# A change to a kernel

A Trainium2 kernel in raw Bass. Each change is traced through the code before it is run; then its result is given, and at the end why.

## The inputs

The reference program's inputs, by name, type and shape:

~~~text
x: float32 [4, 64, 128, 128]
L0_conv_w_qkv: float32 [128, 64]
L0_conv_gamma1: float32 [128]
L0_conv_beta1: float32 [128]
L0_conv_pos_relative: float32 [16, 255]
L0_conv_gate_qr: float32 [1]
L0_conv_gate_kr: float32 [1]
L0_conv_gate_v_pos: float32 [1]
L0_conv_gate_v: float32 [1]
L0_conv_gamma_att: float32 [24]
L0_conv_beta_att: float32 [24]
L0_conv_gamma_v: float32 [16]
L0_conv_beta_v: float32 [16]
L1_conv_weight: float32 [64, 64, 3, 3]
L1_conv_pg_weight: float32 [27, 64, 3, 3]
L1_conv_pg_bias: float32 [27]
L2_conv_weight_loc: float32 [64, 64, 3, 3]
L2_conv_weight_L: float32 [64, 64, 9, 9]
L2_conv_bias_loc: float32 [64]
L2_conv_bias_ro: float32 [64]
L2_conv_eps_w: float32 [64, 64, 9]
L2_conv_eps_b: float32 [64]
L3_conv_W1: float32 [64, 64]
L3_conv_b1: float32 [64]
L3_conv_W2: float32 [576, 64]
L3_conv_b2: float32 [576]
L3_conv_alpha: float32 []
~~~

## The kernel

This version passes the check below. Parts that the changes do not touch are left out, as marked.

~~~python
import concourse.bass as bass
from concourse import mybir
from contextlib import ExitStack
import numpy as np
F32 = mybir.dt.float32
BF16 = mybir.dt.bfloat16
I32 = mybir.dt.int32
ALU = mybir.AluOpType
ACT = mybir.ActivationFunctionType
AX = mybir.AxisListType
B, C, H, W = 4, 64, 128, 128
HW = H * W
# ... lines 13 to 20 left out
PW = 130
# ... lines 22 to 24 left out
class Steps:
    def __init__(self, eng, sem, start=0):
        self.eng, self.sem, self.start, self.n = eng, sem, start, 0
    def add(self, ins):
        ins.then_inc(self.sem, 1)
        self.n += 1
    def wait(self):
        self.eng.wait_ge(self.sem, self.start + self.n)
    def run(self, ins):
        self.add(ins)
        self.wait()
# ... lines 36 to 38 left out
    def sem(self, name):
        self.count += 1
        self.of_layer.append(self.nc.alloc_semaphore(f"{name}_{self.count}"))
        return self.of_layer[-1]
    def layer_done(self):
        self.nc.all_engine_barrier()
        self.nc.clear_and_free_semaphores(self.of_layer)
        self.nc.all_engine_barrier()
        self.of_layer = []
    def settled(self, eng):
        eng.wait_ge(self.loaded, self.loads)
    def sb(self, name, shape, dt=F32):
        return self.ctx.enter_context(self.nc.sbuf_tensor(name, shape, dt))
# ... lines 52 to 54 left out
    env.loads = 16 * len(const_dram)
# ... lines 56 to 63 left out
    here, stated, link = env.sem("half_loaded0"), env.sem("half_stated"), env.sem("stats_chain")
# ... lines 65 to 92 left out
    moments, summed, var_ready, rooted, link = (env.sem(n) for n in ("gn_moments", "gn_summed", "gn_var", "gn_root", "gn_chain"))
# ... lines 94 to 98 left out
        mean, var = env.mv[:, :, 0], env.mv[:, :, 1]
# ... lines 100 to 129 left out
    normed, projected, rectified, stated, link, rooted = (
        env.sem(n) for n in ("x_normed", "qkv_projected", "qkv_rectified", "qkv_stated", "qkv_chain", "qkv_root"))
    kept = env.sem("stats_kept")
# ... lines 133 to 200 left out
def attention_stats(env, x, posrev, v_dram):
# ... lines 202 to 206 left out
        env.sem(n) for n in ("pos_loaded", "pos_grams", "pos_kept", "bc_made", "bc_kept", "ones_set"))
    staged, projected, evacuated, affine, grammed, used, v_scaled, v_stored, link, plink = (
        env.sem(n) for n in ("group_staged", "group_projected", "group_evacuated", "qk_affine", "grammed", "grams_used",
                             "v_affine", "v_stored", "grams_chain", "v_chain"))
    v_ready = env.sem("v_evacuated")
    v_stored1 = env.sem("v_stored1")
    with ExitStack() as m:
        sb = lambda n, s, d=F32: m.enter_context(nc.sbuf_tensor(n, s, d))
# ... lines 215 to 218 left out
        pt = sb("as_pt", [128, 8, HEADS, 128])
# ... lines 220 to 225 left out
        py = m.enter_context(nc.psum_tensor("as_py", [128, 2, 512], F32))
        pg = m.enter_context(nc.psum_tensor("as_pg", [128, 2, 512], F32))
        pb = m.enter_context(nc.psum_tensor("as_pb", [128, 2, 512], F32))
# ... lines 229 to 235 left out
            def load_image(b):
                sp.dma_start(xi[:, b % 2, :, :].rearrange("c h w -> c (h w)"), x[b].rearrange("c h w -> c (h w)")
                             ).then_inc(img[b % 2], 16)
# ... lines 239 to 391 left out
def attention_scales(env):
    nc = env.nc
    summed, var_ready, rooted, const_ready, const_made, link = (
        env.sem(n) for n in ("mom_summed", "att_var", "att_root", "att_const", "att_const_bc", "att_chain"))
    count = float(B * W * H * H)
    with ExitStack() as m:
        t = m.enter_context(nc.sbuf_tensor("sc_t", [128, 8, 3], F32))
        ps = m.enter_context(nc.psum_tensor("sc_p", [128, 512], F32))
# ... lines 400 to 445 left out
def split_qk(env, x, y1, y2):
    nc = env.nc
    N = 8 * H
# ... lines 449 to 451 left out
        env.sem(n) for n in ("sp_staged", "sp_projected", "sp_rectified", "sp_scaled", "sp_high", "sp_rest", "sp_middle", "sp_low"))
    stored = [env.sem("parts_stored0"), env.sem("parts_stored1")]
    with ExitStack() as m:
        sb = lambda n, s, d=F32: m.enter_context(nc.sbuf_tensor(n, s, d))
# ... lines 456 to 461 left out
        ps = m.enter_context(nc.psum_tensor("sp_ps", [128, 2, N], F32))
# ... lines 463 to 465 left out
            def load_image(b):
                sp.dma_start(xi[:, b % 2, :, :].rearrange("c h w -> c (h w)"), x[b].rearrange("c h w -> c (h w)")
                             ).then_inc(img[b % 2], 16)
# ... lines 469 to 546 left out
def attention(env, posrev, picks, y1, y2, v_dram, av_d, den_d, vp_d):
    nc = env.nc
    N = NSEQ * H
# ... lines 550 to 558 left out
    picks_in, cleared = env.sem("picks_loaded"), env.sem("halves_cleared")
# ... lines 560 to 563 left out
    with ExitStack() as m:
        sb = lambda n, s, d=F32: m.enter_context(nc.sbuf_tensor(n, s, d))
# ... lines 566 to 568 left out
        X = sb("at_x", [128, 2, NH // 2, H, 2])
# ... lines 570 to 585 left out
        rows = lambda y, t0, nt, r0, c: y[t0:t0 + nt, r0:r0 + c * HEADS, :]
# ... lines 587 to 605 left out
            def load(k, s):
                px = bass.ds(k * N, N)
                whole = lambda y: y.rearrange("t (r h) f -> (t r) h f", h=HEADS)
                for g, (r0, nt) in enumerate(GROUPS):
                    q0 = 96 + r0 // 2
                    sp.dma_start(aq[q0:q0 + 4 * nt, s, :, :], whole(y1[0, 0:nt, :, px])).then_inc(arrived[s], 16)
                    for e in range(nt):
                        sp.dma_start(kb[q0 + 4 * e:q0 + 4 * e + 4, s, :, :], whole(y1[1, g:g + 1, :, px])).then_inc(arrived[s], 16)
# ... lines 614 to 618 left out
            def store(k, s):
                sp.wait_ge(av_out, 4 * k + 4)
                sp.wait_ge(vp_out, 4 * k + 4)
                for j in range(4):
                    src = o1[32 * j:32 * j + 9, s, :, :]
                    every4 = lambda d: d.rearrange("r (a f) p -> r a f p", f=4)[:, :, j, :]
                    sp.dma_start(every4(av_d[bass.ds(k, 1)].rearrange("o c h n p -> (o c) (h n) p")), src[0:8]
                                 ).then_inc(stored[s], 16)
                    sp.dma_start(every4(den_d[bass.ds(k, 1)].rearrange("o h n p -> o (h n) p")), src[8:9]
                                 ).then_inc(stored[s], 16)
                    sp.dma_start(vp_d[bass.ds(k, 1)].rearrange("o c h n p -> (o c) (h n) p")[:, :, 32 * j:32 * j + 32],
                                 o2[32 * j:32 * j + 8, s, :, :]).then_inc(stored[s], 16)
# ... lines 631 to 926 left out
def normalise_attention(env, av_d, den_d, vp_d, zav_d, zvp_d):
    nc = env.nc
    N = 2 * NSEQ * H
# ... lines 930 to 933 left out
    av_ready, vp_ready, stated, kept, link = (
        env.sem(n) for n in ("nz_av", "nz_vp", "nz_stated", "nz_kept", "nz_chain"))
    summed, var_ready, rooted = env.sem("z_summed"), env.sem("z_var"), env.sem("z_root")
    with ExitStack() as m:
        sb = lambda n, s, d=F32: m.enter_context(nc.sbuf_tensor(n, s, d))
        av, vp, den = sb("nz_av", [128, 2, N]), sb("nz_vp", [128, 2, N]), sb("nz_den", [128, 2, N])
        inv = sb("nz_inv", [128, B, NSEQ * H])
        now = sb("nz_now", [128, 2, 4, 6])
        st = sb("nz_st", [128, 2, 16, 24])
        t = sb("nz_t", [128, 10, 2])
        ps = m.enter_context(nc.psum_tensor("nz_ps", [128, 512], F32))
        block = m.enter_context(nc.Block())
        def load(eng, b, i, s):
            for half in range(2):
                for e in range(2):
                    k = b * 16 + half * 8 + i * 2 + e
                    dst = lambda d: d[64 * half:64 * half + 64, s, e * 1024:e * 1024 + 1024]
                    src = lambda d: d[bass.ds(k, 1)].rearrange("o c h n p -> (o h) c (n p)")
                    eng.dma_start(dst(av), src(av_d)).then_inc(loaded[s], 16)
                    eng.dma_start(dst(vp), src(vp_d)).then_inc(loaded[s], 16)
                    eng.dma_start(dst(den), den_d[bass.ds(k, 1)].rearrange("o h n p -> (o h) (n p)")
                                  .rearrange("h (c f) -> h c f", c=1).broadcast_to([HEADS, VD, NSEQ * H])).then_inc(loaded[s], 16)
# ... lines 956 to 989 left out
        def _(dve):
# ... lines 991 to 1010 left out
            mean, var = t[:, 0:2, 0], t[:, 0:2, 1]
# ... lines 1012 to 1034 left out
def add_attention(env, x, zav_d, zvp_d, x1):
    nc = env.nc
    P = H // 2
    loaded = [env.sem("aa_loaded0"), env.sem("aa_loaded1")]
    stored = [env.sem("aa_stored0"), env.sem("aa_stored1")]
    scaled, mixed, summed, stated, aggregated, kept = (
        env.sem(n) for n in ("aa_scaled", "aa_mixed", "aa_summed", "aa_stated", "aa_aggr", "aa_kept"))
    with ExitStack() as m:
        sb = lambda n, s, d=F32: m.enter_context(nc.sbuf_tensor(n, s, d))
        za, zp = sb("aa_a", [128, 2, 64, P]), sb("aa_p", [128, 2, 64, P])
        xs, xo = sb("aa_x", [128, 2, P, 64]), sb("aa_o", [128, 2, P, 64])
        st, every = sb("aa_st", [128, 16, 6]), sb("aa_every", [128, B, 96])
        block = m.enter_context(nc.Block())
        @block.sync
        def _(sp):
            def load(b, s):
                for z, d in ((za, zav_d), (zp, zvp_d)):
                    sp.dma_start(z[:, s, :, :], d.rearrange("b s r w p -> b (s r) w p")[bass.ds(b, 1), :, :, P * s:P * s + P]
                                 .rearrange("o r w p -> (o r) w p")).then_inc(loaded[s], 16)
                for half in range(2):
                    sp.dma_start(xs[64 * half:64 * half + 64, s, :, :],
                                 x[bass.ds(b, 1), :, P * s:P * s + P, 64 * half:64 * half + 64].rearrange("o c h w -> (o c) h w")
                                 ).then_inc(loaded[s], 16)
# ... lines 1058 to 1100 left out
def load_padded(sp, xp, x, b, sem, read=None):
    img = x[bass.ds(b, 1)].rearrange("o c h w -> (o c) h w")
    sp.dma_start(xp[0:64, 1:H + 1, 1:W + 1], img).then_inc(sem, 16)
    sp.dma_start(xp[64:128, 0:H, 1:W + 1], img).then_inc(sem, 16)
def clear_borders(nc, xp, c):
    c.add(nc.vector.memset(xp[0:64, 0:1, :], 0.0))
    c.add(nc.vector.memset(xp[0:64, H + 1:H + 2, :], 0.0))
    c.add(nc.vector.memset(xp[64:128, H:H + 2, :], 0.0))
    c.add(nc.vector.memset(xp[0:64, 1:H + 1, 0:PW:PW - 1], 0.0))
    c.add(nc.vector.memset(xp[64:128, 0:H, 0:PW:PW - 1], 0.0))
    c.wait()
def normalise_padded(env, c, xp, b):
    nc = env.nc
    for p0, p1, r0, r1 in ((0, 128, 1, H), (0, 64, H, H + 1), (64, 128, 0, 1)):
        v = xp[p0:p1, r0:r1, 1:W + 1]
        c.add(nc.vector.tensor_scalar(v, v, env.gsc[p0:p1, bass.ds(b, 1)], env.gsh[p0:p1, bass.ds(b, 1)], ALU.mult, ALU.add))
# ... lines 1117 to 1125 stand in the diff
    x_in = [env.sem(f"xp_loaded{q}") for q in range(4)]
    wl, cleared, link, normed = (env.sem(n) for n in ("dcw_loaded", "borders_cleared", "dc_chain", "xp_normed"))
    xt_done, xt_out, t_stored, z_stored = (env.sem(n) for n in ("xt_done", "xt_out", "table_stored", "table_zeroed"))
    next_in, next_normed, piece_turned, piece_out = (
        env.sem(n) for n in ("next_rows_loaded", "next_rows_normed", "piece_turned", "piece_out"))
    conv_done, conv_out, prt_done, mask_out, idx_ready = (
        env.sem(n) for n in ("offsets_done", "offsets_out", "offsets_turned", "mask_out", "indices_ready"))
    row_in = [env.sem(f"row_gathered{r}") for r in range(4)]
    sampled = [env.sem(f"row_sampled{r}") for r in range(4)]
    turned = [env.sem(f"row_turned{r}") for r in range(4)]
    st_out, o_done, o_out = (env.sem(n) for n in ("samples_out", "group_done", "group_out"))
    raw_in = [env.sem("raw_loaded0"), env.sem("raw_loaded1")]
# ... lines 1138 to 1143 stand in the diff
        xt = sb("dc_xt", [128, H + 3, C])
        nxt = sb("dc_nx", [128, 4, W])
        gt = sb("dc_g", [128, 4, KK, 4, C])
# ... lines 1147 to 1153 stand in the diff
        vi = sb("dc_vi", [128, 4, 2, KK], I32)
        ix = sb("dc_ixf", [128, 4, KK])
# ... lines 1156 to 1168 stand in the diff
        wt = pt[:, 128:416].rearrange("p (s r k a) -> p s r k a", s=2, r=4, k=KK)
# ... lines 1170 to 1176 stand in the diff
                consume(2 * i + 1, 1, i)
            params(b, G - 1, 1)
            if b + 1 < B:
                early(b + 1)
            consume(G - 2, 0, NP - 1)
# ... lines 1182 to 1186 left out
        def _(sp):
            sp.dma_start(wp[:, :, :], pgw).then_inc(wl, 16)
            sp.dma_start(wd[:, :, :], dcw).then_inc(wl, 16)
            def load_image(b):
                if b:
                    sp.wait_ge(conv_done, b * G)
                for q in range(4):
                    rows = x1[b, :, 32 * q:32 * q + 32, :]
                    sp.dma_start(xp[0:64, 32 * q + 1:32 * q + 33, 1:W + 1], rows).then_inc(x_in[q], 16)
                    sp.dma_start(xp[64:128, 32 * q:32 * q + 32, 1:W + 1], rows).then_inc(x_in[q], 16)
            def load_next(b, i):
                for par in range(2):
                    sp.dma_start(nxt[64 * par:64 * par + 64, :, :],
                                 x1[b].rearrange("c (n j a) w -> c n a j w", a=2, j=4)[:, bass.ds(i, 1), par, :, :]
                                 .rearrange("c o j w -> c (o j) w")).then_inc(next_in, 16)
# ... lines 1202 to 1212 stand in the diff
                rows = xt[:, bass.ds(y, n), :]
                for dx in range(2):
                    sp.dma_start(table[b].rearrange("y x f -> x y f")[1 - dx:1 - dx + W, bass.ds(y, n), 2 * C * dx:2 * C * dx + 2 * C],
                                 bass.AP(tensor=rows.tensor, offset=rows.offset, ap=[rows.ap[0], (C, n), (1, 2 * C)])
                                 ).then_inc(t_stored, 16)
            for q in range(4):
                sp.wait_ge(xt_out, 4 * q + 4)
                store(0, 32 * q, 32 if q < 3 else TL - 96)
            for b in range(B):
# ... lines 1222 to 1237 stand in the diff
                            load_next(b + 1, i + 1)
# ... lines 1239 to 1244 stand in the diff
            for b in range(B):
                image = table[b].rearrange("y x f -> (y x) f")
                def consume(g, s, i):
                    pool.wait_ge(t_stored, 16 * (8 + 2 * NP * b))
                    pool.wait_ge(idx_ready, b * G + g + 1)
                    for r in range(4):
                        if r % 2 == 0:
                            if b or not isinstance(g, int) or g:
                                pool.wait_ge(sampled[r], b * G + g)
                                pool.wait_ge(sampled[r + 1], b * G + g)
                            pool.wait_ge(gated, (b * G + g) * 2 + r // 2 + 1)
# ... lines 1256 to 1262 left out
        def _(act):
            act.wait_ge(wl, 32)
            for q in range(16):
                act.wait_ge(xt_done, q + 1)
                nc.scalar.activation(xt[:, 1 + 8 * q:9 + 8 * q, :], ps[:, q % 2, :].rearrange("p (a c) -> p a c", c=C),
                                     ACT.Copy).then_inc(xt_out, 1)
            for b in range(B):
                more = b + 1 < B
                if more:
                    act.wait_ge(t_stored, 16 * (8 + 2 * NP * b))
                def params(b, g, s):
                    n = b * G + g
                    act.wait_ge(conv_done, n + 1)
                    act.wait_ge(prt_done, n)
                    nc.scalar.activation(off[0:32, :], pc[:, :], ACT.Identity, bias=env.vecs[0:32, V_PGB:V_PGB + 1]).then_inc(conv_out, 1)
                    act.wait_ge(placed, n + 1)
                    act.wait_ge(idx_ready, n)
# ... lines 1280 to 1285 stand in the diff
                                             scale=env.gsc[:, b + 1:b + 2]).then_inc(next_normed, 1)
                    act.wait_ge(turned[3], n + 1)
                    act.wait_ge(o_done, n)
                    for j in range(5):
                        nc.scalar.activation(stt[:, j, :], ps[:, j, :], ACT.Copy).then_inc(st_out, 1)
                    if more and s == 0:
                        act.wait_ge(piece_turned, b * NP + i + 1)
# ... lines 1293 to 1298 stand in the diff
            for y in range(0, H, 2):
                if y % 32 == 0:
                    pe.wait_ge(normed, 3 * (y // 32 + 1))
# ... lines 1302 to 1307 left out
            for b in range(B):
                more = b + 1 < B
                def params(b, g, s):
                    n = b * G + g
                    if isinstance(g, int) and g == 0:
                        pe.wait_ge(normed, 13 * b + 13)
                    pe.wait_ge(conv_out, n)
                    convolve(nc, pc[:, :], wp, xp, 4 * g).then_inc(conv_done, 1)
                    pe.wait_ge(conv_out, n + 1)
                    pe.wait_ge(idx_ready, n)
                    pe.wait_ge(mask_out, n)
                    for r in range(4):
                        i = nc.tensor.matmul(prm[:, r, :], off[:, 128 * r:128 * r + 128], env.ident[:, 0:32], start=True, stop=True)
                    i.then_inc(prt_done, 1)
                def consume(g, s, i):
                    n = b * G + g
                    for r in range(4):
                        pe.wait_ge(sampled[r], n + 1)
                        if r == 0:
                            pe.wait_ge(st_out, 5 * n)
                            if more and s == 1:
                                pe.wait_ge(piece_out, b * NP + i + 1)
                        for j in range(5):
                            for a in range(4):
                                t = nc.tensor.matmul(ps[:, j, 128 * r:128 * r + 128],
# ... lines 1333 to 1338 stand in the diff
                        if j == 0 and more and s == 0:
                            pe.wait_ge(next_normed, b * NP + i + 1)
# ... lines 1341 to 1351 stand in the diff
            c.add(nc.vector.memset(zero[:, :, :], 0.0))
            c.add(nc.vector.memset(off[:, :], 0.0))
# ... lines 1354 to 1359 stand in the diff
                    c.add(nc.vector.memset(base0[:, r, 1, k:k + 1], float(k % 3)))
            c.wait()
            c.add(nc.vector.tensor_scalar(base0[:, :, 1, :], base0[:, :, 1, :], env.vecs[:, V_W:V_W + 1], None, ALU.add))
            clear_borders(nc, xp, c)
            nc.vector.tensor_copy(base[:, :, :, :], base0[:, :, :, :]).then_inc(cleared, 1)
            dve.wait_ge(cleared, 1)
            start = c.n
            PARAM, CONSUME = 15, 0
            def normalise(b):
                for q in range(4):
                    dve.wait_ge(x_in[q], 32 * b + 32)
                    for p0, p1, r0, r1 in ((0, 128, 32 * q + 1, 32 * q + 32), (0, 64, 32 * q + 32, 32 * q + 33), (64, 128, 32 * q, 32 * q + 1)):
                        part = xp[p0:p1, r0:r1, 1:W + 1]
                        nc.vector.tensor_scalar(part, part, env.gsc[p0:p1, b:b + 1], env.gsh[p0:p1, b:b + 1], ALU.mult, ALU.add
                                                ).then_inc(normed, 1)
# ... lines 1375 to 1377 left out
            for b in range(B):
                def params(b, g, s):
# ... lines 1380 to 1406 left out
                def consume(g, s, i):
                    n = b * G + g
                    for r in range(4):
                        dve.wait_ge(row_in[r], (n + 1) * 16 * KK)
                        if r < 2:
                            dve.wait_ge(turned[r + 2], n)
                        else:
                            dve.wait_ge(turned[r - 2], n + 1)
# ... lines 1415 to 1441 stand in the diff
    with (
        nc.sbuf_tensor("bw_L", [128, C, KK, KK], F32) as L,
        nc.sbuf_tensor("bw_loc", [128, C, KK], F32) as loc,
        nc.sbuf_tensor("bw_eps", [128, C, KK], F32) as eps,
        nc.sbuf_tensor("bw_low", [128, KK, KK], F32) as low,
        nc.sbuf_tensor("bw_d", [128, C * KK + 1], F32) as d,
        nc.sbuf_tensor("bw_e", [128, C * KK + 1], F32) as e,
        nc.sbuf_tensor("bw_s", [128, C, KK], F32) as acc,
        nc.Block() as block,
    ):
        N = C * KK
# ... lines 1453 to 1464 left out
        def _(dve):
# ... lines 1466 to 1472 left out
            flat = L[:, :, :, :].rearrange("p o a b -> p o (a b)")
# ... lines 1474 to 1488 left out
            c.add(nc.vector.tensor_tensor(bias, bias, env.vecs[:, V_BLOC:V_BLOC + 1], ALU.add))
            c.run(nc.vector.tensor_tensor(acc[:, :, :], acc[:, :, :], d[:, 0:N].rearrange("p (o a) -> p o a", a=KK), ALU.add))
            c.add(nc.vector.memset(wst[64:128, 3:6, :], 0.0))
            for k in range(KK):
                ky, kx = k // 3, k % 3
# ... lines 1494 to 1503 stand in the diff
    raw_in = [env.sem("cv_raw_loaded0"), env.sem("cv_raw_loaded1")]
# ... lines 1505 to 1520 stand in the diff
                load(2 * i + 1, 1)
                store(2 * i, 0)
                load(2 * i + 2, 0)
                store(2 * i + 1, 1)
            load(G - 1, 1)
            store(G - 2, 0)
# ... lines 1527 to 1590 stand in the diff
    CH, GR, R = 4, 4, 8
    N = R // 2 * W
    BANKS, RING, LAG = 5, 15, 6
    GROUPS = [(b, step, g) for b in range(B) for step in range(STEPS) for g in range(GR)]
# ... lines 1595 to 1598 left out
    x_in = [env.sem(f"df_x_loaded{g}") for g in range(GR)]
    copied = [env.sem(f"df_rows_copied{g}") for g in range(GR)]
    w_in, normed, link = (env.sem(n) for n in ("df_w_loaded", "df_normed", "df_chain"))
    raw_in = [env.sem(f"df_raw_loaded{i}") for i in range(CH)]
# ... lines 1603 to 1607 left out
    rooted, logged, seeded, checked, scaled, refined, moved, stepout, o_out = (env.sem(n) for n in (
# ... lines 1609 to 1611 left out
    with ExitStack() as m:
        sb = lambda n, s, d=F32: m.enter_context(nc.sbuf_tensor(n, s, d))
# ... lines 1614 to 1621 left out
        p1 = m.enter_context(nc.psum_tensor("df_p1", [128, N], F32))
        py = m.enter_context(nc.psum_tensor("df_py", [128, N], F32))
        pn = m.enter_context(nc.psum_tensor("df_pn", [128, N], F32))
        pk = m.enter_context(nc.psum_tensor("df_pk", [128, BANKS, N], F32))
        block = m.enter_context(nc.Block())
        rows = lambda n: n.rearrange("p (r w) -> p r w", w=W)
# ... lines 1628 to 1630 left out
        def shifted(n, k):
            y = top(n) + (k % 2 if k < 6 else 2)
            kx = k // 2 if k < 6 else k - 6
# ... lines 1634 to 1643 left out
        def _(sp):
            def load(b, g):
                for s in range(2):
                    sp.dma_start(h[64 * s:64 * s + 64, g * ROWS + 1:(g + 1) * ROWS + 1:2, 1:W + 1], alternate(x3, b, g, s)
                                 ).then_inc(x_in[g], 16)
# ... lines 1649 to 1654 left out
            def store(o):
                sp.wait_ge(o_out, o + 1)
                for dst, p in piece(out, o):
                    sp.dma_start(dst, rows(yo[p, o % CH, :])).then_inc(stored[o % CH], 16)
# ... lines 1659 to 1810 left out
            def add(n, into, other, earlier=0):
                pool.wait_ge(squared, KK * n + other + 1)
                if earlier:
                    pool.wait_ge(nadded, 6 * n + earlier)
                a = sq[:, (KK * n + into) % RING, :]
                nc.gpsimd.tensor_tensor(a, a, sq[:, (KK * n + other) % RING, :], ALU.add).then_inc(nadded, 1)
# ... lines 1817 to 1839 left out
        def _(dve):
# ... lines 1841 to 1887 left out
            for n in range(NC):
                q, c = n // CH, n % CH
                b, step, g = GROUPS[q]
                for k in range(KK):
# ... lines 1892 to 1899 left out
                    bias = V_B2 + (k // 2 if k < 6 else k - 3)
# ... lines 1901 to 1911 left out
def program(nc, ins, out):
    with ExitStack() as ctx:
        env = Env(nc, ctx)
        env.vecs = env.sb("vecs", [128, NVEC])
        env.mv = env.sb("mv", [128, B, 2])
        env.gsc = env.sb("gsc", [128, B])
        env.gsh = env.sb("gsh", [128, B])
        env.gavg = env.sb("gavg", [128, 128])
        env.ident = env.sb("ident", [128, 128])
        env.headsum = env.sb("headsum", [128, 128])
        env.same_head = env.sb("same_head", [128, 33])
        env.wqkv = env.sb("wqkv", [64, O2])
        env.s1 = env.sb("s1", [128, 1])
        env.t1 = env.sb("t1", [128, 1])
        env.tmp = env.sb("tmp", [128, 16])
        env.mom = env.sb("mom", [128, 3, 2])
        env.hconst = env.sb("hconst", [128, HEADS])
        env.alpha = env.sb("alpha", [64, 2])
        env.ab = env.sb("ab", [64, 4])
        env.vavg = env.sb("vavg", [128, 128])
        env.zc = env.sb("zc", [128, 3])
        env.coef = env.sb("coef", [128, 3])
# ... lines 1934 to 1949 left out
        zav_d = nc.dram_tensor("zav_d", (B, 2, 64, W // 2, H), F32, kind="Internal").ap()
        zvp_d = nc.dram_tensor("zvp_d", (B, 2, 64, W // 2, H), F32, kind="Internal").ap()
        x1 = nc.dram_tensor("x1", (B, C, H, W), F32, kind="Internal").ap()
        normalise_attention(env, av_d, den_d, vp_d, zav_d, zvp_d)
        add_attention(env, x, zav_d, zvp_d, x1)
# ... lines 1955 to 1966 stand in the diff
    f = {k: np.asarray(v) for k, v in i.items()}
    order = np.array([h * 16 + c for c in range(4) for h in range(8)] + [h * 16 + 4 + c for c in range(4) for h in range(8)]
                     + [h * 16 + 8 + c for h in range(8) for c in range(8)])
# ... lines 1970 to 1990 left out
    for kx in range(3):
# ... lines 1992 to 1997 left out
    gavg = ((p[:, None] % 64 // 2) == (p[None, :] % 64 // 2)).astype(np.float32) * np.float32(0.25)
# ... lines 1999 to 2010 left out
    for ky in range(3):
        for kx in range(3):
# ... lines 2013 to 2027 left out
    for s in range(2):
        half = slice(64 * s, 64 * s + 64)
        b1[half, half] = f["L3_conv_W1"].T
        for kx in range(3):
# ... lines 2032 to 2036 left out
def kernel(**inputs):
# ... lines 2038 to 2040 left out
    arrays, ins = {}, {}
    for name, a in layout(inputs).items():
        arrays[f"in_{name}"] = a
        ins[name] = nc.dram_tensor(f"in_{name}", a.shape, mybir.dt.from_np(a.dtype), kind="ExternalInput").ap()
# ... lines 2045 to 2048 left out
~~~

## The check

Each version is built for the chip and then run in the instruction-level simulator with its race detector on. The run must end, and the outputs must be finite and agree with the reference within bounds. A version can fail by a data race, a semaphore race, a deadlock, NaN or inf, wrong values, a read of memory that it has not written, or a refusal by the build. The simulator fills memory that was never written with NaN and refuses most reads of bytes that still belong to an earlier tile.

## Change 1, to the kernel above

~~~diff
--- before.py
+++ after.py
@@ -1117,9 +1117,9 @@
 def convolve(nc, out, weights, xp, row, steps=None):
     for i in range(6):
         ky, kx = i // 3 * 2, i % 3
-        last = nc.tensor.matmul(out, weights[:, i, :], xp[:, bass.ds(row + ky, 4), kx:kx + W], start=(i == 0), stop=(i == 5))
+        last = nc.tensor.matmul(out, weights[:, i, :], xp[:, row + ky:row + ky + 4, kx:kx + W] if isinstance(row, int) else xp[:, bass.ds(row + ky, 4), kx:kx + W], start=(i == 0), stop=(i == 5))
     return last
-def deformable(env, x1, pgw, dcw, table, x2):
+def deformable(env, x1, pgw, dcw, table, x2, wst, bias, st, gsc2, gsh2, x3):
     nc = env.nc
     G = H // 4
     NP = G // 2
@@ -1138,6 +1138,14 @@
     out_st = [env.sem("x2_stored0"), env.sem("x2_stored1")]
     stated, kept = env.sem("x2_stated"), env.sem("x2_kept")
     gated, placed = env.sem("rows_gated"), env.sem("places_read")
+    cv_in = [env.sem("cv_rows_loaded0"), env.sem("cv_rows_loaded1")]
+    craw_in = [env.sem("cv_raw_loaded0"), env.sem("cv_raw_loaded1")]
+    cv_st = [env.sem("x3_stored0"), env.sem("x3_stored1")]
+    cv_normed, cv_done, cv_out, cv_stated, cv_kept = (
+        env.sem(n) for n in ("cv_rows_normed", "cv_done", "cv_out", "x3_stated", "x3_kept"))
+    moments, summed, var_ready, rooted, gn_link, gn_ready = (
+        env.sem(n) for n in ("x2_moments", "x2_summed", "x2_var", "x2_root", "x2_chain", "x2_scales"))
+    edge = env.sem("cv_edge_rows_normed")
     with ExitStack() as m:
         sb = lambda n, s, d=F32: m.enter_context(nc.sbuf_tensor(n, s, d))
         xp = sb("dc_xp", [128, PW, PW])
@@ -1147,7 +1155,9 @@
         sm = sb("dc_s", [128, 2, 4, KK + 1, C])
         stt = sb("dc_st", [128, 5, 512])
         wp, wd = sb("dc_wp", [128, 6, 32]), sb("dc_wd", [128, 5, C])
-        zero = sb("dc_z", [65, 2, 128])
+        zero = sb("dc_z", [128, 2, 128])
+        cvx = sb("dc_cvx", [128, 2, 6, PW])
+        gn = sb("dc_gn", [128, 4])
         off = sb("dc_off", [128, 512])
         base0, base = sb("dc_base0", [128, 4, 2, KK]), sb("dc_base", [128, 4, 2, KK])
         v, fl, fr, l1 = (sb("dc_" + n, [128, 4, 2, KK]) for n in ("v", "fl", "fr", "l1"))
@@ -1156,13 +1166,12 @@
         mk = sb("dc_mk", [128, 4, KK])
         wx = sb("dc_wx", [128, 2, 4, KK])
         idx = sb("dc_idx", [128, 2, 4, KK], I32)
-        raw, xo = sb("dc_raw", [64, 2, 512]), sb("dc_xo", [64, 2, 512])
-        now = sb("dc_now", [64, 2, 6])
+        raw, xo = sb("dc_raw", [128, 2, 512]), sb("dc_xo", [128, 2, 512])
+        now = sb("dc_now", [128, 2, 6])
         gate = sb("dc_gate", [1, 1])
-        st = sb("dc_stat", [64, B, G * 6])
         pc = m.enter_context(nc.psum_tensor("dc_pc", [32, 512], F32))
         pt = m.enter_context(nc.psum_tensor("dc_pt", [128, 512], F32))
-        po = m.enter_context(nc.psum_tensor("dc_po", [64, 512], F32))
+        po = m.enter_context(nc.psum_tensor("dc_po", [128, 512], F32))
         ps = m.enter_context(nc.psum_tensor("dc_ps", [128, 5, 512], F32))
         block = m.enter_context(nc.Block())
         prm = pt[:, 0:128].rearrange("p (r c) -> p r c", c=32)
@@ -1170,7 +1179,11 @@
         def pairs(eng, b, params, consume, early=lambda b: None, late=lambda b: None):
             if b == 0:
                 params(0, 0, 0)
-            with eng.Fori(0, NP - 1) as i:
+            params(b, 1, 1)
+            consume(0, 0, 0)
+            params(b, 2, 0)
+            consume(1, 1, 0)
+            with eng.Fori(1, NP - 1) as i:
                 params(b, 2 * i + 1, 1)
                 consume(2 * i, 0, i)
                 params(b, 2 * i + 2, 0)
@@ -1202,11 +1215,15 @@
             load_image(0)
             sp.wait_ge(cleared, 1)
             n = 0
+            for b in range(B):
+                for y in (0, H + 1, H + 2):
+                    sp.dma_start(x2[b, :, y, :], zero[0:64, 0, :]).then_inc(z_stored, 16)
+                    n += 1
             for tab in table:
                 for y in (slice(0, 65), slice(65, 130)):
                     for xs, f in ((slice(0, 1), 0), (slice(129, 130), 0), (slice(128, 130), 128)):
                         w = xs.stop - xs.start
-                        sp.dma_start(tab[y, xs, f:f + 128], zero[:, 0:w, :]).then_inc(z_stored, 16)
+                        sp.dma_start(tab[y, xs, f:f + 128], zero[0:65, 0:w, :]).then_inc(z_stored, 16)
                         n += 1
             sp.wait_ge(z_stored, 16 * n)
             def store(b, y, n):
@@ -1222,16 +1239,34 @@
                 more = b + 1 < B
                 if more:
                     load_next(b + 1, 0)
+                def load_conv(g, s):
+                    for half in range(2):
+                        sp.dma_start(cvx[64 * half:64 * half + 64, s, :, 1:W + 1],
+                                     x2[bass.ds(b - 1, 1), :, bass.ds(4 * g + half, 6), :].rearrange("o c h w -> (o c) h w")
+                                     ).then_inc(cv_in[s], 16)
+                    sp.dma_start(raw[64:128, s, :], x2[bass.ds(b - 1, 1), :, bass.ds(4 * g + 1, 4), :]
+                                 .rearrange("o c h w -> (o c) (h w)")).then_inc(craw_in[s], 16)
+                if b:
+                    for s in range(2):
+                        sp.wait_ge(out_st[s], 16 * b * G // 2)
+                    for s in range(2):
+                        load_conv(s, s)
                 def params(b, g, s):
                     sp.dma_start(
-                        raw[:, s, :], x1.rearrange("b c h w -> b c (h w)")[bass.ds(b, 1), :, bass.ds(g * 512, 512)]
+                        raw[0:64, s, :], x1.rearrange("b c h w -> b c (h w)")[bass.ds(b, 1), :, bass.ds(g * 512, 512)]
                         .rearrange("o c f -> (o c) f")).then_inc(raw_in[s], 16)
                 def consume(g, s, i):
                     sp.wait_ge(o_out, b * G + g + 1)
-                    sp.dma_start(x2.rearrange("b c h w -> b c (h w)")[bass.ds(b, 1), :, bass.ds(g * 512, 512)]
-                                 .rearrange("o c f -> (o c) f"), xo[:, s, :]).then_inc(out_st[s], 16)
+                    sp.dma_start(x2[bass.ds(b, 1), :, bass.ds(4 * g + 1, 4), :].rearrange("o c h w -> (o c) (h w)"),
+                                 xo[0:64, s, :]).then_inc(out_st[s], 16)
+                    if b:
+                        sp.wait_ge(cv_out, (b - 1) * G + g + 1)
+                        sp.dma_start(x3[bass.ds(b - 1, 1), :, bass.ds(4 * g, 4), :].rearrange("o c h w -> (o c) (h w)"),
+                                     xo[64:128, s, :]).then_inc(cv_st[s], 16)
+                        if not isinstance(g, int) or g + 2 < G:
+                            load_conv(g + 2, s)
                     if more and s == 0:
-                        last = isinstance(g, int)
+                        last = isinstance(g, int) and g == G - 2
                         sp.wait_ge(piece_out, b * NP + i + 1)
                         store(b + 1, 8 * i, TL - 8 * (NP - 1) if last else 8)
                         if not last:
@@ -1239,6 +1274,7 @@
                 pairs(sp, b, params, consume, early=load_image)
             for s in range(2):
                 sp.wait_ge(out_st[s], 16 * B * G // 2)
+                sp.wait_ge(cv_st[s], 16 * (B - 1) * G // 2)
         @block.gpsimd
         def _(pool):
             nc.gpsimd.memset(gate[:, :], 0.0).then_inc(gated, 1)
@@ -1280,6 +1316,20 @@
                     nc.scalar.activation(mk[:, :, :], prm[:, :, 18:27], ACT.Sigmoid).then_inc(mask_out, 1)
                 def consume(g, s, i):
                     n = b * G + g
+                    if b:
+                        if isinstance(g, int) and g == 0:
+                            act.wait_ge(gn_ready, b)
+                        act.wait_ge(cv_in[s], 16 * (n - G - s) + 32)
+                        t = nc.scalar.activation(cvx[:, s, :, 1:W + 1], cvx[:, s, :, 1:W + 1], ACT.Identity, bias=gsh2[:, b - 1:b],
+                                                 scale=gsc2[:, b - 1:b])
+                        if isinstance(g, int) and g in (0, G - 1):
+                            t.then_inc(edge, 1)
+                            act.wait_ge(edge, 2 * b - 1 if g == 0 else 2 * b)
+                            y = 0 if g == 0 else 5
+                            t = nc.scalar.activation(cvx[0:64, s, y, 1:W + 1], zero[0:64, 0, :], ACT.Copy)
+                            if g:
+                                t = nc.scalar.activation(cvx[64:128, s, 4:6, 1:W + 1], zero[64:128, :, :], ACT.Copy)
+                        t.then_inc(cv_normed, 1)
                     if more and s == 0:
                         act.wait_ge(next_in, 32 * (b * NP + i + 1))
                         nc.scalar.activation(nxt[:, :, :], nxt[:, :, :], ACT.Identity, bias=env.gsh[:, b + 1:b + 2],
@@ -1293,6 +1343,8 @@
                         nc.scalar.activation(xt[:, bass.ds(8 * i + 1, 8), :], ps[:, 0, :].rearrange("p (a c) -> p a c", c=C),
                                              ACT.Copy).then_inc(piece_out, 1)
                 pairs(act, b, params, consume)
+                act.wait_ge(var_ready, b + 1)
+                nc.scalar.activation(gn[:, 0:1], gn[:, 3:4], ACT.Sqrt).then_inc(rooted, 1)
         @block.tensor
         def _(pe):
             pe.wait_ge(wl, 32)
@@ -1333,6 +1385,10 @@
                                                      sm[:, r % 2, a, 2 * j:2 * j + 2, :].rearrange("p k c -> p (k c)"),
                                                      env.ident[:, :], start=(a == 0), stop=(a == 4 - 1))
                         t.then_inc(turned[r], 1)
+                        if r == 1 and b:
+                            pe.wait_ge(cv_normed, n - G + 1)
+                            pe.wait_ge(cv_out, n - G)
+                            convolve(nc, po[64:128, :], wst, cvx[:, s, :, :], 0).then_inc(cv_done, 1)
                     pe.wait_ge(o_out, n)
                     for j in range(5):
                         pe.wait_ge(st_out, 5 * n + j + 1)
@@ -1341,11 +1397,13 @@
                             for k in range(4):
                                 t = nc.tensor.transpose(ps[:, 0, 128 * k:128 * k + 128], nxt[:, k, :], env.ident[:, :])
                             t.then_inc(piece_turned, 1)
-                        t = nc.tensor.matmul(po[:, :], wd[:, j, :], stt[:, j, :], start=(j == 0), stop=(j == 4))
+                        t = nc.tensor.matmul(po[0:64, :], wd[:, j, :], stt[:, j, :], start=(j == 0), stop=(j == 4))
                     t.then_inc(o_done, 1)
                 if b == 0:
                     pe.wait_ge(xt_out, 16)
                 pairs(pe, b, params, consume)
+                pe.wait_ge(moments, b + 1)
+                nc.tensor.matmul(pt[:, 416:418], env.gavg[:, :], env.mv[:, b, :], start=True, stop=True).then_inc(summed, 1)
         @block.vector
         def _(dve):
             c = Steps(dve, link)
@@ -1354,6 +1412,7 @@
             c.add(nc.vector.memset(xt[:, 0:1, :], 0.0))
             c.add(nc.vector.memset(xt[:, H + 1:H + 3, :], 0.0))
             c.add(nc.vector.memset(sm[:, :, :, KK, :], 0.0))
+            c.add(nc.vector.memset(cvx[:, :, :, 0:PW:PW - 1], 0.0))
             for r in range(4):
                 for k in range(KK):
                     c.add(nc.vector.memset(base0[:, r, 0, k:k + 1], float(r + k // 3)))
@@ -1415,27 +1474,55 @@
                         w = wt[:, s, r, :, :].rearrange("p k (a o) -> p k a o", o=1).broadcast_to([128, KK, 4, C])
                         nc.vector.tensor_tensor(sm[:, r % 2, :, 0:KK, :].rearrange("p a k c -> p k a c"), gt[:, r, :, :, :], w,
                                                 ALU.mult).then_inc(sampled[r], 1)
+                    if b:
+                        k = n - G
+                        dve.wait_ge(cv_done, k + 1)
+                        dve.wait_ge(craw_in[s], (k - s) * 8 + 16)
+                        dve.wait_ge(cv_st[s], (k - s) * 8)
+                        nc.vector.scalar_tensor_tensor(out=xo[64:128, s, :], in0=po[64:128, :], scalar=bias[64:128, 0:1],
+                                                       in1=raw[64:128, s, :], op0=ALU.add, op1=ALU.add).then_inc(cv_out, 1)
+                        dve.wait_ge(cv_out, k + 1)
+                        dve.wait_ge(cv_kept, k)
+                        nc.vector.bn_stats(now[64:128, s, :], xo[64:128, s, :]).then_inc(cv_stated, 1)
+                        dve.wait_ge(cv_stated, k + 1)
+                        nc.vector.tensor_scalar(st[64:128, b - 1, :][:, bass.ds(g * 6, 6)], now[64:128, s, :], 1.0, None, ALU.mult
+                                                ).then_inc(cv_kept, 1)
                     dve.wait_ge(o_done, n + 1)
                     for r in range(4):
                         dve.wait_ge(sampled[r], n + 1)
                     dve.wait_ge(raw_in[s], (n - s) * 8 + 16)
                     dve.wait_ge(out_st[s], (n - s) * 8)
-                    nc.vector.tensor_tensor(xo[:, s, :], po[:, :], raw[:, s, :], ALU.add).then_inc(o_out, 1)
+                    nc.vector.tensor_tensor(xo[0:64, s, :], po[0:64, :], raw[0:64, s, :], ALU.add).then_inc(o_out, 1)
                     dve.wait_ge(o_out, n + 1)
                     dve.wait_ge(kept, n)
-                    nc.vector.bn_stats(now[:, s, :], xo[:, s, :]).then_inc(stated, 1)
+                    nc.vector.bn_stats(now[0:64, s, :], xo[0:64, s, :]).then_inc(stated, 1)
                     dve.wait_ge(stated, n + 1)
-                    nc.vector.tensor_scalar(st[:, :, :].rearrange("p b f -> p (b f)")[:, bass.ds(n * 6, 6)], now[:, s, :], 1.0, None, ALU.mult).then_inc(kept, 1)
+                    nc.vector.tensor_scalar(st[0:64, b, :][:, bass.ds(g * 6, 6)], now[0:64, s, :], 1.0, None, ALU.mult).then_inc(kept, 1)
                 pairs(dve, b, params, consume, late=normalise)
-            dve.wait_ge(kept, B * G)
-            c = Steps(dve, link, start + B * G * (PARAM + CONSUME))
-            full_moments(env, c, st)
+                dve.wait_ge(kept, (b + 1) * G)
+                c = Steps(dve, gn_link, 7 * b)
+                mean, var = env.mv[:, b, 0:1], env.mv[:, b, 1:2]
+                c.run(nc.vector.bn_aggr(env.mv[0:64, b, :], st[0:64, b, :]))
+                c.run(nc.vector.tensor_copy(env.mv[64:128, b, :], env.mv[0:64, b, :]))
+                c.run(nc.vector.tensor_tensor(gn[:, 0:1], mean, mean, ALU.mult))
+                nc.vector.tensor_tensor(var, var, gn[:, 0:1], ALU.add).then_inc(moments, 1)
+                dve.wait_ge(summed, b + 1)
+                c.run(nc.vector.tensor_copy(gn[:, 1:2], pt[:, 416:417]))
+                c.run(nc.vector.tensor_tensor(gn[:, 2:3], gn[:, 1:2], gn[:, 1:2], ALU.mult))
+                c.run(nc.vector.tensor_tensor(gn[:, 3:4], pt[:, 417:418], gn[:, 2:3], ALU.subtract))
+                nc.vector.tensor_scalar_add(gn[:, 3:4], gn[:, 3:4], 1e-5).then_inc(var_ready, 1)
+                dve.wait_ge(rooted, b + 1)
+                c.run(nc.vector.reciprocal(gsc2[:, b:b + 1], gn[:, 0:1]))
+                assert c.n == 7
+                nc.vector.scalar_tensor_tensor(out=gsh2[:, b:b + 1], in0=gn[:, 1:2], scalar=-1.0, in1=gsc2[:, b:b + 1],
+                                               op0=ALU.mult, op1=ALU.mult).then_inc(gn_ready, 1)
+                dve.wait_ge(gn_ready, b + 1)
 def full_moments(env, c, st):
     nc = env.nc
     for b in range(B):
-        c.add(nc.vector.bn_aggr(env.mv[0:64, b, :], st[:, b, :]))
+        c.add(nc.vector.bn_aggr(env.mv[64:128, b, :], st[64:128, b, :]))
     c.wait()
-    c.run(nc.vector.tensor_copy(env.mv[64:128, :, :], env.mv[0:64, :, :]))
+    c.run(nc.vector.tensor_copy(env.mv[0:64, :, :], env.mv[64:128, :, :]))
 def bayes_weights(env, ins, wst, bias):
     nc = env.nc
     loaded, e_ready, e_done, l_done, link = (env.sem(n) for n in ("bw_loaded", "bw_abs", "bw_exp", "bw_ln", "bw_chain"))
@@ -1494,10 +1581,11 @@
                 p = slice(64 * (ky % 2), 64 * (ky % 2) + 64)
                 c.add(nc.vector.tensor_copy(wst[p, ky // 2 * 3 + kx, :], acc[p, :, k]))
             c.wait()
-def convolution(env, ins, x2, x3):
+def convolution(env, x2, x3, wst, bias, st, gsc2, gsh2):
     nc = env.nc
     G = H // 4
-    x_in = [env.sem("cv_x_loaded0"), env.sem("cv_x_loaded1")]
+    b = B - 1
+    x_in = [env.sem(f"cv_x_loaded{q}") for q in range(4)]
     normed, link, conv_done, o_out, stated, kept = (
         env.sem(n) for n in ("cv_x_normed", "cv_chain", "cv_done", "cv_out", "x3_stated", "x3_kept"))
     cleared = env.sem("cv_cleared")
@@ -1505,16 +1593,11 @@
     out_st = [env.sem("x3_stored0"), env.sem("x3_stored1")]
     with ExitStack() as m:
         sb = lambda n, s, d=F32: m.enter_context(nc.sbuf_tensor(n, s, d))
-        wst, bias = sb("cv_w", [128, 6, C]), sb("cv_bias", [128, 1])
-        st = sb("cv_stat", [64, B, G * 6])
-        bayes_weights(env, ins, wst, bias[:, :])
-        padded = [sb("cv_xp0", [128, PW, PW]), sb("cv_xp1", [128, PW, PW])]
-        raw, xo = sb("cv_raw", [64, 2, 512]), sb("cv_xo", [64, 2, 512])
-        now = sb("cv_now", [64, 2, 6])
-        po = m.enter_context(nc.psum_tensor("cv_po", [64, 2, 512], F32))
+        xp = sb("cv_xp", [128, PW, PW])
+        raw, xo = sb("cv_raw", [128, 2, 512]), sb("cv_xo", [128, 2, 512])
+        now = sb("cv_now", [128, 2, 6])
+        po = m.enter_context(nc.psum_tensor("cv_po", [128, 2, 512], F32))
         block = m.enter_context(nc.Block())
-        flat = lambda x, b, g: (x.rearrange("b c h w -> b c (h w)")[bass.ds(b, 1), :, bass.ds(g * 512, 512)]
-                                .rearrange("o c f -> (o c) f"))
         def ahead(eng, load, store):
             load(0, 0)
             with eng.Fori(0, G // 2 - 1) as i:
@@ -1527,64 +1610,59 @@
             store(G - 1, 1)
         @block.sync
         def _(sp):
-            def load_image(b):
-                sp.wait_ge(cleared, 1)
-                sp.dma_start(padded[b % 2][0:64, 1:H + 1, 1:W + 1], x2[b]).then_inc(x_in[b % 2], 16)
-                sp.dma_start(padded[b % 2][64:128, 0:H, 1:W + 1], x2[b]).then_inc(x_in[b % 2], 16)
-            load_image(0)
-            for b in range(B):
-                if b + 1 < B:
-                    if b:
-                        sp.wait_ge(conv_done, b * G)
-                    load_image(b + 1)
-                def load(g, s):
-                    sp.dma_start(raw[:, s, :], flat(x2, b, g)).then_inc(raw_in[s], 16)
-                def store(g, s):
-                    sp.wait_ge(o_out, b * G + g + 1)
-                    sp.dma_start(flat(x3, b, g), xo[:, s, :]).then_inc(out_st[s], 16)
-                ahead(sp, load, store)
+            for q in range(4):
+                rows = x2[b, :, 32 * q + 1:32 * q + 33, :]
+                sp.dma_start(xp[0:64, 32 * q + 1:32 * q + 33, 1:W + 1], rows).then_inc(x_in[q], 16)
+                sp.dma_start(xp[64:128, 32 * q:32 * q + 32, 1:W + 1], rows).then_inc(x_in[q], 16)
+            def load(g, s):
+                sp.dma_start(raw[64:128, s, :], x2[b:b + 1, :, bass.ds(4 * g + 1, 4), :].rearrange("o c h w -> (o c) (h w)")
+                             ).then_inc(raw_in[s], 16)
+            def store(g, s):
+                sp.wait_ge(o_out, g + 1)
+                sp.dma_start(x3[b:b + 1, :, bass.ds(4 * g, 4), :].rearrange("o c h w -> (o c) (h w)"), xo[64:128, s, :]
+                             ).then_inc(out_st[s], 16)
+            ahead(sp, load, store)
             for s in range(2):
-                sp.wait_ge(out_st[s], 16 * B * G // 2)
+                sp.wait_ge(out_st[s], 16 * G // 2)
         @block.scalar
         def _(act):
             act.wait_ge(cleared, 1)
-            for b in range(B):
-                act.wait_ge(x_in[b % 2], 32 * (b // 2) + 32)
-                for p0, p1, r0, r1 in ((0, 128, 1, H), (0, 64, H, H + 1), (64, 128, 0, 1)):
-                    v = padded[b % 2][p0:p1, r0:r1, 1:W + 1]
-                    nc.scalar.activation(v, v, ACT.Identity, scale=env.gsc[p0:p1, b:b + 1], bias=env.gsh[p0:p1, b:b + 1]
+            for q in range(4):
+                act.wait_ge(x_in[q], 32)
+                for p0, p1, r0, r1 in ((0, 128, 32 * q + 1, 32 * q + 32), (0, 64, 32 * q + 32, 32 * q + 33), (64, 128, 32 * q, 32 * q + 1)):
+                    v = xp[p0:p1, r0:r1, 1:W + 1]
+                    nc.scalar.activation(v, v, ACT.Identity, scale=gsc2[p0:p1, b:b + 1], bias=gsh2[p0:p1, b:b + 1]
                                          ).then_inc(normed, 1)
         @block.tensor
         def _(pe):
-            for b in range(B):
-                with pe.Fori(0, G // 2) as i:
-                    pe.wait_ge(normed, 3 * b + 3)
+            pe.wait_ge(cleared, 1)
+            for q in range(4):
+                pe.wait_ge(normed, min(3 * q + 6, 12))
+                for i in range(4 * q, 4 * q + 4):
                     for s in range(2):
-                        pe.wait_ge(o_out, b * G + 2 * i)
-                        convolve(nc, po[:, s, :], wst, padded[b % 2], 8 * i + 4 * s).then_inc(conv_done, 1)
+                        pe.wait_ge(o_out, 2 * i)
+                        convolve(nc, po[64:128, s, :], wst, xp, 8 * i + 4 * s).then_inc(conv_done, 1)
         @block.vector
         def _(dve):
             c = Steps(dve, link)
-            for xp in padded:
-                clear_borders(nc, xp, c)
+            clear_borders(nc, xp, c)
             nc.vector.memset(now[:, :, :], 0.0).then_inc(cleared, 1)
             dve.wait_ge(cleared, 1)
-            with dve.Fori(0, B) as b:
-                with dve.Fori(0, G // 2) as i:
-                    for s in range(2):
-                        n = b * G + 2 * i + s
-                        dve.wait_ge(conv_done, n + 1)
-                        dve.wait_ge(raw_in[s], (n - s) * 8 + 16)
-                        dve.wait_ge(out_st[s], (n - s) * 8)
-                        nc.vector.scalar_tensor_tensor(out=xo[:, s, :], in0=po[:, s, :], scalar=bias[0:64, 0:1], in1=raw[:, s, :],
-                                                       op0=ALU.add, op1=ALU.add).then_inc(o_out, 1)
-                        dve.wait_ge(kept, n)
-                        dve.wait_ge(o_out, n + 1)
-                        nc.vector.bn_stats(now[:, s, :], xo[:, s, :]).then_inc(stated, 1)
-                        dve.wait_ge(stated, n + 1)
-                        nc.vector.tensor_scalar(st[:, :, :].rearrange("p b f -> p (b f)")[:, bass.ds(n * 6, 6)], now[:, s, :],
-                                                1.0, None, ALU.mult).then_inc(kept, 1)
-            dve.wait_ge(kept, B * G)
+            with dve.Fori(0, G // 2) as i:
+                for s in range(2):
+                    n = 2 * i + s
+                    dve.wait_ge(conv_done, n + 1)
+                    dve.wait_ge(raw_in[s], (n - s) * 8 + 16)
+                    dve.wait_ge(out_st[s], (n - s) * 8)
+                    nc.vector.scalar_tensor_tensor(out=xo[64:128, s, :], in0=po[64:128, s, :], scalar=bias[64:128, 0:1],
+                                                   in1=raw[64:128, s, :], op0=ALU.add, op1=ALU.add).then_inc(o_out, 1)
+                    dve.wait_ge(kept, n)
+                    dve.wait_ge(o_out, n + 1)
+                    nc.vector.bn_stats(now[64:128, s, :], xo[64:128, s, :]).then_inc(stated, 1)
+                    dve.wait_ge(stated, n + 1)
+                    nc.vector.tensor_scalar(st[64:128, b, :][:, bass.ds(n * 6, 6)], now[64:128, s, :],
+                                            1.0, None, ALU.mult).then_inc(kept, 1)
+            dve.wait_ge(kept, G)
             full_moments(env, c, st)
 def dynamic_filters(env, ins, x3, out):
     nc = env.nc
@@ -1955,12 +2033,16 @@
         env.layer_done()
         group_norm(env, 1)
         table = [nc.dram_tensor(f"corners{b}", (TL, TL, 4 * C), F32, kind="Internal").ap() for b in range(B)]
-        x2 = nc.dram_tensor("x2", (B, C, H, W), F32, kind="Internal").ap()
-        deformable(env, x1, ins["pgw"], ins["dcw"], table, x2)
-        env.layer_done()
-        group_norm(env, 2)
+        x2 = nc.dram_tensor("x2", (B, C, H + 3, W), F32, kind="Internal").ap()
         x3 = nc.dram_tensor("x3", (B, C, H, W), F32, kind="Internal").ap()
-        convolution(env, ins, x2, x3)
+        with ExitStack() as m:
+            sb = lambda n, s: m.enter_context(nc.sbuf_tensor(n, s, F32))
+            wst, bias, st = sb("cv_w", [128, 6, C]), sb("cv_bias", [128, 1]), sb("cv_stat", [128, B, H // 4 * 6])
+            gsc2, gsh2 = sb("cv_gsc", [128, B]), sb("cv_gsh", [128, B])
+            bayes_weights(env, ins, wst, bias[:, :])
+            deformable(env, x1, ins["pgw"], ins["dcw"], table, x2, wst, bias, st, gsc2, gsh2, x3)
+            env.layer_done()
+            convolution(env, x2, x3, wst, bias, st, gsc2, gsh2)
         group_norm(env, 3)
         dynamic_filters(env, ins, x3, out)
 def layout(i):
~~~

### Trace

1. The hunks in order.
- `convolve` slices plainly when `row` is an int. `deformable` gains `wst, bias, st, gsc2, gsh2, x3`.
- 18 new semaphores (`cv_in`, `craw_in`, `cv_st`, `cv_*`, the `x2_*` norm set, `edge`).
- SBUF: `zero` to 128 partitions; new `cvx` [128,2,6,130] and `gn`; `raw`, `xo`, `now` to 128 partitions; `dc_stat` removed. PSUM: `po` to 128 partitions.
- `pairs` peels groups 0 and 1.
- SP: zero rows of `x2`, `load_conv`, `x3` stores. ACT: normalises `cvx`, takes a root. PE: convolves into `po[64:128]`, does the `gavg` matmul into `pt[:, 416:418]`. DVE: `cvx` column memset, bias, residual and stats, group norm per image.
- `full_moments` reads partitions 64:128. `convolution` handles only image 3. `x2` has H+3 rows; `group_norm(env, 2)` goes.

2. Space. `deformable` in bytes per partition: xp 67600, xt 33536, nxt 2048, gt 36864, sm 20480, stt 10240, wp+wd 2048, zero 1024, cvx 6240, off 2048, raw+xo 8192, the small index tiles about 3000, cv_stat 3072, cv_w 1536. That is about 198000. The printed constants of `env` add a few thousand. The limit is about 212992, so the margin exceeds 5 KiB. PSUM stays pc, pt, po and five banks of ps, eight in all.

3. `x2` rows. Interior group g is stored at rows 4g+1..4g+4; rows 0, 129 and 130 are zeroed. `load_conv(g)` reads rows 4g+half to 4g+half+5. For g=31 the lower half reads 124..129 and the upper 125..130, within 131. The weights hold ky=0 and ky=2 in the lower half and ky=1 in the upper, with `wst[64:128, 3:6, :]` zero. Output row r uses lower padded rows 4g+r and 4g+r+2 and upper padded row 4g+1+r, which is correct.

4. Are padding rows still zero after the affine? At g=0, y=0 is rewritten in the lower half. At g=31, lower row 5 (padded 129) and upper rows 4:6 (129, 130) are rewritten. `edge` gains 2 per image, and the waits are 2b-1 and 2b: 1, 2 for b=1 and 5, 6 for b=3. Both edge groups arrive as ints, group 0 only because it was peeled. At g=31 the lower copy has no increment and only the second carries `cv_normed`; ScalarE is strict FIFO by the Trainium skill's tensor engine page, and the increment sits on the last of two copies on one queue. That leans on in-order completion.

5. Load counts. `cv_in[s]` gains 32 per load. For b=1, g=0: 16*0+32 = 32. g=2: 16*2+32 = 64. For b=2, g=1: n-G-s = 32, wait 544 = 32*17, the seventeenth load in slot 1. `craw_in[s]`: k=32, s=0 gives 272 = 16*17. `load_conv(g+2, s)` goes out only after `cv_out >= (b-1)*G+g+1`, hence after the DVE read and, through `cv_done`, after PE read `cvx[:, s]`. Two loads on one counter never fill each other's wait.

6. Is `x2` of image b-1 in DRAM before it is read? SP waits `out_st[s] >= 16*b*G//2`: 256 for b=1, which is 16 stores per slot. The zero rows are covered by `z_stored` at 16*n with n = 12+24. Closed.

7. Does the peel break counts? `last` now needs `g == G - 2`; at g=0 SP stores 8 rows and loads piece 1. The Fori runs i=1..14, so groups 3..30 get their parameters and 2..29 are consumed. `consume(1, 1, 0)` passes i=0, matching `piece_out` b*NP+1. The pool's skip of `sampled` waits still applies only to group 0 of image 0.

8. Deadlock inside a trip. PE at r=1 raises `turned[1]` before waiting `cv_normed`. DVE's r=3 needs `turned[1]`, so it is served. DVE waits `cv_done` only after all four `sampled`. ACT normalises `cvx` at the start of consume, needing only `cv_in` and, at g=0, `gn_ready`. No cycle appears.

9. Deadlock at an image's end. DVE raises `moments` after pairs; PE raises `summed` after its pairs; DVE raises `var_ready`; ACT raises `rooted`; DVE raises `gn_ready`. Each engine has finished the same `pairs(b)` work. Lines 1182 to 1186 of the tail are left out. Steps per image: aggregate, copy, square, copy, square, subtract, reciprocal = 7, as asserted, with start 7*b.

10. Can PE write `prm` in bank `pt` for the next group while DVE reads `pt[:, 416:418]`? PE's next `prm` matmul waits `conv_out n+1`. ACT produces that in `params(b+1, 1, 1)`, after `act.wait_ge(var_ready, b + 1)`. `var_ready` follows both DVE reads through `c.run`. Columns 416:418 also lie past `wt` (128:416). Conversely, the `summed` matmul waits `moments`, behind DVE's last product from `wt`. Closed.

11. Bank `po` is now shared. Can DVE read `po[0:64]` of group n-1 while PE convolves into `po[64:128]` of n? PE has waited `sampled[0] >= n+1`, and DVE reaches that only after `dve.wait_ge(o_out, n)` of the previous group. Ordered.

12. The other direction: DVE reads `po[64:128]` after `cv_done`, while PE writes `po[0:64]` once `o_out >= n` and `st_out` allow. No wait on `cv_out` of this group stands before those matmuls, so they can overlap in one bank. The partitions are quadrants 2,3 against 0,1. The Trainium skill's PSUM page states that different quadrants of one bank may be accessed together and ran clean, and that `first_mm` clears only the quadrants written. Neither group loses bits or bytes.

13. Operand legality. `scalar_tensor_tensor` has one PSUM input; po, raw, bias and xo all start at 64. The variance subtract has one PSUM input. The matmul to `po[64:128]` uses 64 weight columns at column 64. `bias[64:128]` is computed over all partitions with `env.vecs[:, V_BLOC:V_BLOC + 1]`; whether the layout repeats that column in the upper half is in left-out lines.

14. Norm. `gsc2` = 1/sqrt(var+1e-5) and `gsh2` = -mean*gsc2, with the 0.25 average over two channels and two copies. The body of `group_norm` is left out, so whether index 2 also picked an affine is not printed; no affine shows in the printed names.

15. `convolution`. DMA writes and `clear_borders` are disjoint: rows 1..128 lower, 0..127 upper, columns 1..128. PE's `normed` waits are 6, 9, 12, 12; quarter q reads up to padded row 32q+33, in quarter q+1. Slot reuse waits `o_out >= 2*i`. Stats go to `st[64:128, 3]`; images 0..2 were filled in `deformable`, and `full_moments` reads that half and copies to 0:64.

16. Weighing. No printed line gives a fault. The riskiest new access is the DVE read of `po[64:128]` beside PE writes to `po[0:64]`, closed by the quadrant split in `po[0:64, :]` and `po[64:128, :]`. Residual doubt lies in the upper half of the bias column, a possible affine, and a detector stricter than quadrants. The forecast is a pass.

Verdict before the run: it passes the check (chance of passing: 77 in 100).

### Result

The version passed the check. It also gave the right result on a Trainium2 chip.

## Why change 1 passed

A near version deadlocked:

~~~text
DeadlockException: Deadlock detected!
simulate(): machine quiescent with 6 timeline(s) still parked — deadlock:
  Core 0: DVE waits for PE, PE waits for ACT, ACT waits for SP, SP waits for DVE.
  The program has branches, so an instruction said to be still to come may never run.
  Core 0: DVE is stuck at I-14494 (EventSemaphore, just after kernel.py:1475): group_done_157 (Sem145) is 2 and must be >= 3. PE I-11224 (Matmult, kernel.py:1400) would add 1, but comes 13 instructions after I-11202, where PE is stuck; 21 more instructions would add to it.
[cut]
~~~

From that version to this one:

~~~diff
--- before.py
+++ after.py
@@ -1267,5 +1267,5 @@
                             load_conv(g + 2, s)
                     if more and s == 0:
-                        last = isinstance(g, int)
+                        last = isinstance(g, int) and g == G - 2
                         sp.wait_ge(piece_out, b * NP + i + 1)
                         store(b + 1, 8 * i, TL - 8 * (NP - 1) if last else 8)
~~~

The easiest place to break is the peeled start of `pairs`. `consume(0, 0, 0)` passes a plain int, while SP decides its final piece with `last`. With only `isinstance(g, int)`, group 0 counts as last: SP stores 130 - 120 = 10 rows instead of 8 and skips `load_next(b + 1, 1)`.

The near run shows the rest. In group 2, i is 1, so ACT waits `next_in` at 32*(0+1+1) = 64 for image 0, but only one piece, 32, was loaded. ACT stands before its `stt` copies, so PE likely stops on `st_out`; the message prints no semaphore for PE. DVE's `group_done` is 2 and must be >= 3, which is `dve.wait_ge(o_done, n + 1)` with n = 2. SP waits `o_out` for 3 before it could go on. That is the printed cycle.

The rule comes from the code: each piece that ACT awaits needs its `load_next`, and only group G - 2 may omit one. `last = isinstance(g, int) and g == G - 2` keeps this: `consume(G - 2, 0, NP - 1)` is the true last piece, and group 0 loads piece 1. Peeled `consume(1, 1, 0)` has s = 1 and skips the branch.

The trace in hindsight. The forecast was right. Step 7 decided it: at g=0 SP "stores 8 rows and loads piece 1", the very point where the near version goes wrong (it hangs later, in group 2), though the trace did not follow the missing load to ACT.

Step 8 is false in one word: "needing only `cv_in` and, at g=0, `gn_ready`". ACT also waits `edge` at groups 0 and 31; its own preceding activation raises it, so no cycle follows. The other numbers recount correctly, including 544, 272, 36 zero stores and about 198000 bytes.

Steps 9 and 10 leaned on the left-out tail of `pairs`, steps 13 and 14 on the unseen layout and `group_norm`. The pass and the separate chip run settle these doubts for the values checked; the chip's right result also speaks for the bank sharing of step 12.

To carry over. When loop trips are peeled so that an index becomes a plain int, check every `isinstance(g, int)` test in the callbacks: one that meant "last trip" now also catches the first, and may drop a prefetch that another engine awaits.
